# PSUM bank layout of the edge grouping phase: rank counts, the bucket iota operand and the transposed edge features

A Trainium2 kernel in raw Bass, reviewed for correctness before it was run.

## The reference

~~~python
import numpy as np
import jax
import jax.numpy as jnp
def _softmax(x, axis=-1):
    return jax.nn.softmax(x, axis=axis)
def _gelu(x):
    return jax.nn.gelu(x, approximate=True)
def _silu(x):
    return jax.nn.silu(x)
def _sigmoid(x):
    return jax.nn.sigmoid(x)
def _layernorm(x, axis=-1, eps=1e-05):
    m = jnp.mean(x, axis=axis, keepdims=True)
    v = jnp.var(x, axis=axis, keepdims=True)
    return (x - m) / jnp.sqrt(v + eps)
def _scatter_add(tgt, idx, src, axis=0):
    return tgt.at[idx].add(src)
def _segment_sum(src, seg, n):
    return jax.ops.segment_sum(src, seg, n)
kernel_name = 'mk_gnn_preln_d1_gnn_r8_da88e5'
def setup_inputs(seed: int=0):
    np.random.seed(seed)
    _w = jnp.asarray
    def _rec_inputs():
        import jax
        import jax.numpy as jnp
        _gk = jax.random.key(seed)
        x = -0.000202 + 1 * jax.random.normal(jax.random.fold_in(_gk, 1), (12500, 128), jnp.float32)
        _s = jax.random.randint(jax.random.fold_in(_gk, 2), (200000,), 0, 12500, jnp.int32)
        _d = jax.random.randint(jax.random.fold_in(_gk, 3), (200000,), 0, 12500, jnp.int32)
        _loop = jnp.arange(12500, dtype=jnp.int32)
        src = jnp.concatenate([_s, _d, _loop])
        dst = jnp.concatenate([_d, _s, _loop])
        _o = jnp.argsort(dst, stable=True)
        src = src[_o]
        dst = dst[_o]
        edge_attr_64 = -5.3897e-05 + 0.999841 * jax.random.normal(jax.random.fold_in(_gk, 11), (412500, 64), jnp.float32)
        return (x, src, dst, edge_attr_64)
    x, src, dst, edge_attr_64 = _rec_inputs()
    def _L0_gnn_setup():
        import jax, jax.numpy as jnp
        import numpy as np
        N, E, D, DE, H = (6250, 50000, 128, 64, 8)
        EPS = 1e-05
        SLOPE = 0.2
        key = jax.random.key(seed)
        ks = jax.random.split(key, 16)
        def lin(k, fan_in, fan_out):
            return (jax.random.normal(k, (fan_in, fan_out), jnp.float32) / np.sqrt(fan_in)).astype(jnp.float32)
        return {'node_features': jax.random.normal(ks[0], (N, D), jnp.float32), 'edge_features': jax.random.normal(ks[1], (E, DE), jnp.float32), 'Wn': lin(ks[2], D, D), 'bn': jnp.zeros((D,), jnp.float32), 'Wq': lin(ks[3], D, D), 'bq': jnp.zeros((D,), jnp.float32), 'Wk': lin(ks[4], D, D), 'bk': jnp.zeros((D,), jnp.float32), 'Wv': lin(ks[5], D, D), 'bv': jnp.zeros((D,), jnp.float32), 'We': lin(ks[6], DE, D), 'be': jnp.zeros((D,), jnp.float32), 'A1': lin(ks[7], 3 * D, D), 'b1': jnp.zeros((D,), jnp.float32), 'A2': lin(ks[8], D, H), 'b2': jnp.zeros((H,), jnp.float32), 'gamma': jnp.ones((D,), jnp.float32), 'beta': jnp.zeros((D,), jnp.float32), 'edge_index': jax.random.randint(ks[9], (2, E), 0, N, dtype=jnp.int32)}
    _L0_gnn_all = _L0_gnn_setup()
    _L0_gnn_in = {k: v for k, v in _L0_gnn_all.items() if k in ('Wn', 'bn', 'Wq', 'bq', 'Wk', 'bk', 'Wv', 'bv', 'We', 'be', 'A1', 'b1', 'A2', 'b2', 'gamma', 'beta')}
    del _L0_gnn_all
    return {'x': x, 'src': src, 'dst': dst, 'edge_attr_64': edge_attr_64, 'L0_gnn_Wn': _L0_gnn_in['Wn'], 'L0_gnn_bn': _L0_gnn_in['bn'], 'L0_gnn_Wq': _L0_gnn_in['Wq'], 'L0_gnn_bq': _L0_gnn_in['bq'], 'L0_gnn_Wk': _L0_gnn_in['Wk'], 'L0_gnn_bk': _L0_gnn_in['bk'], 'L0_gnn_Wv': _L0_gnn_in['Wv'], 'L0_gnn_bv': _L0_gnn_in['bv'], 'L0_gnn_We': _L0_gnn_in['We'], 'L0_gnn_be': _L0_gnn_in['be'], 'L0_gnn_A1': _L0_gnn_in['A1'], 'L0_gnn_b1': _L0_gnn_in['b1'], 'L0_gnn_A2': _L0_gnn_in['A2'], 'L0_gnn_b2': _L0_gnn_in['b2'], 'L0_gnn_gamma': _L0_gnn_in['gamma'], 'L0_gnn_beta': _L0_gnn_in['beta']}
def reference(x, src, dst, edge_attr_64, L0_gnn_Wn, L0_gnn_bn, L0_gnn_Wq, L0_gnn_bq, L0_gnn_Wk, L0_gnn_bk, L0_gnn_Wv, L0_gnn_bv, L0_gnn_We, L0_gnn_be, L0_gnn_A1, L0_gnn_b1, L0_gnn_A2, L0_gnn_b2, L0_gnn_gamma, L0_gnn_beta):
    import jax
    import jax.numpy as jnp
    def _L0_gnn_ref(node_features, edge_features, Wn, bn, Wq, bq, Wk, bk, Wv, bv, We, be, A1, b1, A2, b2, gamma, beta, edge_index):
        import jax, jax.numpy as jnp
        import numpy as np
        N, E, D, DE, H = (6250, 50000, 128, 64, 8)
        EPS = 1e-05
        SLOPE = 0.2
        num_nodes = node_features.shape[0]
        h = node_features @ Wn + bn
        q = node_features @ Wq + bq
        k = node_features @ Wk + bk
        v = node_features @ Wv + bv
        eh = edge_features @ We + be
        src, tgt = (edge_index[0], edge_index[1])
        attn_in = jnp.concatenate([q[src], k[tgt], eh], axis=-1)
        hmid = jax.nn.leaky_relu(attn_in @ A1 + b1, SLOPE)
        scores = jax.nn.leaky_relu(hmid @ A2 + b2, SLOPE)
        w = jax.nn.softmax(scores.mean(axis=-1), axis=0)
        out = jax.ops.segment_sum(w[:, None] * v[tgt], src, num_segments=num_nodes)
        y = h + out
        mu = y.mean(axis=-1, keepdims=True)
        var = y.var(axis=-1, keepdims=True)
        return gamma * (y - mu) / jnp.sqrt(var + EPS) + beta
    edge_index = jnp.stack([src, dst])
    h = jnp.maximum(_layernorm(x, axis=-1), 0.0)
    x = x + _L0_gnn_ref(h, edge_attr_64, L0_gnn_Wn, L0_gnn_bn, L0_gnn_Wq, L0_gnn_bq, L0_gnn_Wk, L0_gnn_bk, L0_gnn_Wv, L0_gnn_bv, L0_gnn_We, L0_gnn_be, L0_gnn_A1, L0_gnn_b1, L0_gnn_A2, L0_gnn_b2, L0_gnn_gamma, L0_gnn_beta, edge_index)
    return x
_drawn_inputs = setup_inputs
def setup_inputs(seed=0):
    import zlib
    import numpy as np
    out = dict(_drawn_inputs(seed))
    spreads = {'L0_gnn_bn': (0.0, 0.1),
     'L0_gnn_bq': (0.0, 0.8),
     'L0_gnn_bk': (0.0, 0.8),
     'L0_gnn_bv': (0.0, 2.0),
     'L0_gnn_be': (0.0, 0.8),
     'L0_gnn_b1': (0.0, 0.8),
     'L0_gnn_b2': (0.0, 0.8),
     'L0_gnn_gamma': (1.0, 0.2),
     'L0_gnn_beta': (0.0, 0.1)}
    factors = {'edge_attr_64': 48.162,
     'L0_gnn_Wq': 54.797,
     'L0_gnn_Wk': 8.0,
     'L0_gnn_Wv': 64.0,
     'L0_gnn_We': 55.587,
     'L0_gnn_A1': 55.174,
     'L0_gnn_A2': 55.423}
    for name, (base, spread) in spreads.items():
        noise = np.random.default_rng([zlib.crc32(name.encode()), seed]).standard_normal(out[name].shape)
        drawn = base * np.exp(spread * noise) if base else spread * noise
        out[name] = jnp.asarray(drawn.astype(out[name].dtype))
    for name, factor in factors.items():
        out[name] = (out[name] * factor).astype(out[name].dtype)
    return out
~~~

## The kernel before

This version failed with a data race:

~~~text
PsumBankConflict: PSUM bank conflict (core 0): PE WRITE(ps_rank) and the earlier DVE READ(ps_rank) both use PSUM bank 7, partitions 0-31, and nothing orders them: the earlier instruction is DVE instruction #479 and engine PE is only synchronized with DVE instructions through #477. Two engines may not access one 2048-byte PSUM bank within the same 32-partition quadrant at the same time, reads included and whether or not their bytes overlap (here partitions 0-127 on DVE and 0-127 on PE): the bank is one single-ported RAM per partition and the hardware does not arbitrate. On trn2 the NEFF runs to completion and NRT reports TRAINIUM_NC_ERROR_TYPE_PSUM_COLLISION (NRT_EXEC_COMPLETED_WITH_ERR, code 1004), a colliding read can return corrupted data and a colliding Activation or DVE write is mostly dropped; measured for every pairing of a PE write, an Activation read or write and a DVE read or write in one block, clean across quadrants and across banks. Order the two with a semaphore wait, or put them on different banks. (neuron-cc's scheduler fences such pairs, in a pass concourse does not run; Tile serializes the accesses to each PSUM bank.)
Prior Instruction I-5609 : DVE TensorTensor out=[dt.bfloat16@hot_set+1584:[[3168, 128], [1, 792]]] in=[dt.float32@ps_rank_set+396:[[512, 128], [0, 8], [1, 99]], dt.bfloat16@bkt_all_set+16:[[3224, 128], [1, 8], [0, 99]]] op=AluOpType.is_equal  update:S[hot_ready]++1
[cut]
~~~

Parts that the change does not touch are left out, as marked.

~~~python
from contextlib import ExitStack
import concourse.bass as bass
from concourse import mybir
P = 128
PER = 8
GE = P * PER
UNROLL = 4
COPIES = 4
HALF = PER // 2
WIN = 64
EPS = 1e-5
SLOPE = 0.2
PIECES = 2
PART = 18
CHUNKS = PIECES * PART
UNIT = 4
UNITS = CHUNKS // UNIT
CAP = PART * P
FILLED = 14
TAIL = PART - FILLED
EARLY = 96
PAIR = 2 * UNITS
RING = 6
SEG = 64
AHEAD = 2
ALU = mybir.AluOpType
ACT = mybir.ActivationFunctionType
# ... lines 28 to 30 left out
AX_X = mybir.AxisListType.X
AX_XY = mybir.AxisListType.XY
RMAX = bass.bass_isa.ReduceOp.max
RADD = bass.bass_isa.ReduceOp.add
def run_steps(eng, first, loop_from, loop_to, last, step):
    assert (loop_to + 1 - loop_from) % UNROLL == 0
    for s in range(first, loop_from):
# ... lines 38 to 52 left out
def gnn_layer(nc, x, src, dst, edge, Wn, bn, Wq, bq, Wk, bk, Wv, bv, We, be, A1, b1, A2, b2,
              gamma, beta, out):
    N, D = x.shape
    E, DE = edge.shape
    H = A2.shape[1]
    assert D == P and DE == P // 2 and WIN + DE == P
    FULL = E // GE
    LAST = FULL
    NG = FULL + 1
    TAIL0 = E - GE
    AGAIN = FULL * GE - TAIL0
    TR = N // P
    NREM = N - TR * P
    NT = TR + 1
    NPAD = NT * P
    NBK = NT + 1
    ROWS = NBK * CAP
    RW = 272
    U0 = D + 1
    ZROWS = -(-(N + P) // P) * P
    CH = -(-NG // P)
    NU = NT * UNITS
    assert E % GE and N % P and NT % 2 == 0 and PAIR % RING == 0
    q_tab = nc.dram_tensor("q_tab", [NPAD, D], F32).ap()
    kv_tab = nc.dram_tensor("kv_tab", [NPAD, 2 * D], F32).ap()
    CUT = UNROLL * (NG // (PIECES * UNROLL)) + AHEAD
    slots_tab = [nc.dram_tensor(f"slots{h}", [ROWS, RW], F32).ap() for h in range(PIECES)]
    acc = [nc.dram_tensor(f"acc{r}", [ZROWS, D], F32).ap() for r in range(COPIES)]
# ... lines 81 to 85 left out
    with ExitStack() as ctx:
        def sb(name, shape, dt=F32):
            return ctx.enter_context(nc.sbuf_tensor(name, shape, dt))
        def sem(name):
            return ctx.enter_context(nc.semaphore(name))
# ... lines 91 to 117 left out
        NB = 4
        NSTEP = TR // NB
        assert TR % NB == 1
        with ExitStack() as st:
            def tmp(name, shape, dt=F32):
                return st.enter_context(nc.sbuf_tensor(name, shape, dt))
            def psum(name, shape):
                return st.enter_context(nc.psum_tensor(name, shape, F32))
# ... lines 126 to 183 left out
            N_FILLED = 13
            N_MADE = N_FILLED + 10
            N_READY = 12
            ON_DVE = NB - 1
            LOADS = 16
            FIRST_LOADS = 7
            LOOP_END = 16
# ... lines 191 to 197 left out
            with nc.Block() as block:
                @block.gpsimd
                def _(pool):
# ... lines 201 to 207 left out
                    nc.gpsimd.memset(dump[:], 0.0).then_inc(made, 1)
                    nc.gpsimd.memset(ones_b[:], 1.0).then_inc(made, 1)
                    nc.gpsimd.memset(ones_f[:], 1.0).then_inc(made, 1)
                    nc.gpsimd.memset(win[:], 0.0).then_inc(made, 1)
# ... lines 212 to 214 left out
                    nc.gpsimd.affine_select(out=ident[:], in_=ident[:], compare_op=ALU.not_equal, fill=1.0,
                                            base=0, pattern=[[-1, P]], channel_multiplier=1).then_inc(made, 1)
                    nc.gpsimd.affine_select(out=tri_f[:], in_=tri_f[:], compare_op=ALU.is_gt, fill=0.0,
                                            base=0, pattern=[[1, P]], channel_multiplier=-1).then_inc(made, 1)
                    nc.gpsimd.affine_select(out=lower[:], in_=lower[:], compare_op=ALU.is_gt, fill=0.0,
                                            base=0, pattern=[[1, PER], [-1, PER]], channel_multiplier=0).then_inc(made, 1)
                    nc.gpsimd.affine_select(out=tail_mask[:], in_=tail_mask[:], compare_op=ALU.is_ge, fill=0.0,
                                            base=-AGAIN, pattern=[[1, PER]], channel_multiplier=PER).then_inc(made, 1)
                    nc.gpsimd.affine_select(out=dump[:], in_=dump[:], compare_op=ALU.is_ge, fill=float(NT),
                                            base=-AGAIN, pattern=[[1, PER]], channel_multiplier=PER).then_inc(made, 1)
                    nc.gpsimd.iota(part_i[:, 0:1], [[0, 1]], base=0, channel_multiplier=1).then_inc(made, 1)
                    nc.gpsimd.iota(part_i[:, 1:2], [[0, 1]], base=N, channel_multiplier=1).then_inc(made, 1)
                    nc.gpsimd.iota(iota_i[:], [[1, P]], base=0, channel_multiplier=0).then_inc(made, 1)
                    nc.gpsimd.iota(start_i[:], [[CAP, NBK]], base=0, channel_multiplier=0).then_inc(made, 1)
                    nc.gpsimd.iota(slot_of_i[:], [[P, PART]], base=0, channel_multiplier=1).then_inc(made, 1)
                    def add_bias(s, u):
                        pool.wait_ge(raw_ready, s + 1)
# ... lines 232 to 302 left out
                def _(pe):
# ... lines 304 to 306 left out
                    pe.transpose(ps_w[:, 0, P:2 * P], wk[:], ident[:])
                    pe.transpose(ps_w[:, 0, 2 * P:2 * P + DE], we[:], ident[0:DE, 0:DE]).then_inc(w_turned, 1)
                    pe.wait_ge(w_copied, 4)
                    pe.matmul(ps_w[:, 1, 0:P], wqT[:], a1[:, 0, :], start=True, stop=True)
# ... lines 311 to 317 left out
                    def turn(s, u):
# ... lines 319 to 321 left out
                        for k in range(tiles(s)):
                            last = pe.transpose(ps_t[:, u % 2, k * P:(k + 1) * P], xn[:, u % 2, k, :], ident[:])
                        last.then_inc(turned, 1)
                    def project(s, u):
                        pe.wait_ge(hT_ready, s + 1)
# ... lines 327 to 342 left out
                    for c in range(CH):
                        pe.matmul(ps_w[:, 0, c * P:(c + 1) * P], dmin[:, c:c + 1].to_broadcast([P, P]), ident[:],
                                  start=True, stop=True)
                        last = pe.matmul(ps_w[:, 1, c * P:(c + 1) * P], dspan[:, c:c + 1].to_broadcast([P, P]), ident[:],
                                         start=True, stop=True)
                    last.then_inc(span_turned, 1)
                @block.scalar
                def _(act):
# ... lines 351 to 371 left out
                    def copy_last(s, u):
                        act.wait_ge(m_ready, (s + 1) * NB)
                        if at_least(s, 2):
                            act.wait_ge(pool_tab_ready, (s - 1) * 2)
                        nc.scalar.activation(raw[:, u % 2, :], ps_m[:, NB - 1, :], ACT.Copy).then_inc(raw_ready, 1)
                    def step(s, u):
                        if upto_last(s + 1):
# ... lines 379 to 387 left out
                def _(dve):
# ... lines 389 to 416 left out
                    def turned_weights():
                        dve.wait_ge(w_turned, 1)
                        nc.vector.tensor_copy(wqT[:], ps_w[:, 0, 0:P]).then_inc(w_copied, 1)
                        nc.vector.tensor_copy(wkT[:], ps_w[:, 0, P:2 * P]).then_inc(w_copied, 1)
                        nc.vector.tensor_copy(weT[:, 0, :], ps_w[:, 0, 2 * P:2 * P + DE]).then_inc(w_copied, 1)
                        nc.vector.tensor_copy(weT[:, 1, :], ps_w[:, 0, 2 * P:2 * P + DE]).then_inc(w_copied, 1)
                    def constants():
                        dve.wait_ge(made, N_MADE)
                        nc.vector.tensor_copy(part[:, 0:2], part_i[:, 0:2]).then_inc(ready, 1)
                        nc.vector.tensor_scalar(part[0:WIN, 2:3], part_i[0:WIN, 0:1], 0.0, None, ALU.add).then_inc(ready, 1)
                        nc.vector.tensor_scalar(part[WIN:P, 2:3], part_i[WIN:P, 0:1], -float(WIN), None, ALU.add).then_inc(ready, 1)
                        nc.vector.tensor_copy(iota_f[:], iota_i[:]).then_inc(ready, 1)
                        nc.vector.tensor_copy(start_f[:], start_i[:]).then_inc(ready, 1)
                        nc.vector.tensor_copy(slot_of[:], slot_of_i[:]).then_inc(ready, 1)
                        nc.vector.tensor_copy(ident_b[:], ident[:]).then_inc(ready, 1)
                        nc.vector.tensor_copy(before_b[:], tri_f[:]).then_inc(ready, 1)
                    def weights_of():
                        dve.wait_ge(w_made, 1)
# ... lines 435 to 469 left out
                    dve.wait_ge(span_found, 2 * CH)
                    nc.vector.tensor_scalar(dmin[:], dmin[:], float(N - WIN), None, ALU.min).then_inc(span_chain, 1)
                    dve.wait_ge(span_chain, 1)
                    nc.vector.tensor_tensor(dspan[:], dmax[:], dmin[:], ALU.subtract).then_inc(span_chain, 1)
# ... lines 474 to 477 left out
                    dve.wait_ge(span_chain, 5)
                    nc.vector.tensor_scalar(local_i[:], span[:], float(WIN - 1), None, ALU.is_le).then_inc(span_chain, 1)
        def group_edges(s):
            return TAIL0 if known(s) and s == LAST else s * GE
# ... lines 482 to 491 left out
        LOOPS_END = UNROLL * (LAST // UNROLL)
# ... lines 493 to 496 left out
        with ExitStack() as st:
            def tmp(name, shape, dt=F32):
                return st.enter_context(nc.sbuf_tensor(name, shape, dt))
            def psum(name, shape):
                return st.enter_context(nc.psum_tensor(name, shape, F32))
# ... lines 502 to 508 left out
            even = tmp("even", [P, UNROLL, HALF, P])
            odd = tmp("odd", [P, UNROLL, HALF, P])
            hot = tmp("hot", [P, UNROLL, PER, NBK], BF16)
            held = tmp("held", [P, PER, NBK + PER])
            alike = tmp("alike", [P, PER, PER])
            base = tmp("base", [P, NBK])
            full = tmp("full", [P, NBK])
            slot_f = tmp("slot_f", [P, UNROLL, PER])
            slot_i = tmp("slot_i", [P, UNROLL, PER], I32)
            rows = tmp("rows", [P, UNROLL, PER, RW])
            limit = tmp("limit", [P, PER])
            least = tmp("least", [P, 4])
            ps_e = psum("ps_e", [P, 2, HALF, P])
            ps_rel = psum("ps_rel", [P, HALF, P])
            ps_row = psum("ps_row", [P, HALF, 2, 2 * D])
            ps_rank = psum("ps_rank", [P, 512])
            index_in = sem("index_in")
            emptied = [sem(f"emptied{h}") for h in range(PIECES)]
            early_seen = sem("early_seen")
            edges_in = [sem(f"edges_in{u}") for u in range(UNROLL)]
            win_in = [sem(f"win_in{u}") for u in range(UNROLL)]
            padded = sem("padded")
            iota_there = sem("iota_there")
            index_chain = sem("index_chain")
            edge_turned = sem("edge_turned")
            rel_ready = sem("rel_ready")
            rel_spread = sem("rel_spread")
            feats_ready = sem("feats_ready")
            onehot_ready = sem("onehot_ready")
            hot_ready = sem("hot_ready")
            rank_made = sem("rank_made")
            full_ready = sem("full_ready")
            based = sem("based")
            held_ready = sem("held_ready")
            alike_ready = sem("alike_ready")
            slot_chain = sem("slot_chain")
            slot_ready = sem("slot_ready")
            limit_ready = sem("limit_ready")
            row_made = sem("row_made")
            row_done = sem("row_done")
            lo_done = sem("lo_done")
            base_set = sem("base_set")
            ok_chain = sem("ok_chain")
            scattered = [sem(f"scattered{u}") for u in range(UNROLL)]
            NSEG = -(-NG // SEG)
            IOTA0 = 4 * NBK
            assert IOTA0 + NBK <= 512
            with nc.Block() as block:
                @block.sync
                def _(sp):
                    def load_indices(c):
                        g0, g1 = SEG * c, min(SEG * (c + 1), FULL)
                        if c:
                            sp.wait_ge(index_in, 32 * c)
                        for there, here in ((src, src_all), (dst, dst_all)):
                            sp.dma_start(here[:, g0:g1, :], there[g0 * GE:g1 * GE].rearrange("(g p j) -> p g j", p=P, j=PER)
# ... lines 565 to 578 left out
                    def load(s, u):
# ... lines 580 to 584 left out
                        row = sp.value_load(base_i[0:1, bass.ds(s, 1)], min_val=0, max_val=N - WIN)
                        sp.dma_start(win[WIN:P, u, 0, :], kv_tab[bass.ds(row, WIN), :]).then_inc(win_in[u], 16)
                        sp.dma_start(win[0:WIN, u, 1, :], kv_tab[bass.ds(row, WIN), :]).then_inc(win_in[u], 16)
                    flag = sp.value_load(local_i[0:1, 0:1], min_val=0, max_val=1)
                    with sp.If(flag):
# ... lines 590 to 631 left out
                        one_by_one(CUT - AHEAD, CUT - AHEAD + UNROLL, lambda s, u: scatter(s, u, 0 if s < CUT else 1))
                        looped(pool, CUT - AHEAD + UNROLL, LOOPS_END, lambda s, u: scatter(s, u, 1))
                        one_by_one(LOOPS_END, NG, lambda s, u: scatter(s, u, 1))
                        for u in range(UNROLL):
                            pool.wait_ge(scattered[u], 16 * PER * ((NG + UNROLL - 1 - u) // UNROLL))
                @block.tensor
                def _(pe):
                    def turn(s, u):
                        pe.wait_ge(edges_in[u], count(s, u, 16))
                        if at_least(s, 2):
                            pe.wait_ge(feats_ready, s * 2 - 2)
                        for k in range(HALF):
                            last = pe.transpose(ps_e[:, u % 2, k, :], edges[:, u, 2 * k:2 * k + 2, :].rearrange("p j f -> p (j f)"),
                                                ident[:])
                        last.then_inc(edge_turned, 1)
                    def spread(s, u):
                        pe.wait_ge(rel_ready, s + 1)
                        if at_least(s, 1):
                            pe.wait_ge(onehot_ready, s * 2)
                        for k in range(HALF):
                            for x, (p0, p1) in enumerate(((0, WIN), (WIN, P))):
                                last = pe.matmul(ps_rel[p0:p1, k, :],
                                                 rel[:, u, k, x:x + 1].to_broadcast([P, WIN]),
                                                 ident_b[:], start=True, stop=True)
                        last.then_inc(rel_spread, 1)
                    def rank(s, u):
                        pe.wait_ge(hot_ready, s + 1)
                        if at_least(s, 2):
                            pe.wait_ge(based, s - 1)
                        c = u % 2 * 2 * NBK
                        for j in range(PER):
                            pe.matmul(ps_rank[:, c:c + NBK], before_b[:], hot[:, u, j, :], start=(j == 0), stop=False,
                                      skip_group_check=True)
                        for j in range(PER):
                            last = pe.matmul(ps_rank[:, c + NBK:c + 2 * NBK], ones_b[:], hot[:, u, j, :], start=False,
                                             stop=(j == PER - 1), skip_group_check=True)
                        last.then_inc(rank_made, 1)
                    def prepare(s, u):
                        turn(s, u)
                        spread(s, u)
                        rank(s, u)
                    def make_rows(s, u, k):
                        if k == 0:
                            pe.wait_ge(feats_ready, s * 2 + 2)
                            pe.wait_ge(onehot_ready, s * 2 + 2)
                            pe.wait_ge(win_in[u], count(s, u, 32))
                        if at_least(s, 1):
                            pe.wait_ge(row_done, s * HALF - (HALF - 1 - k))
                        pe.matmul(ps_row[:, k, 0, :], even[:, u, k, :], win[:, u, 0, :], start=True, stop=True)
                        pe.matmul(ps_row[:, k, 1, :], odd[:, u, k, :], win[:, u, 1, :], start=True, stop=True
                                  ).then_inc(row_made, 1)
                    def step(s, u):
                        if in_group(s, AHEAD):
                            prepare(s + AHEAD, (u + AHEAD) % UNROLL)
                        for k in range(HALF):
                            make_rows(s, u, k)
                    flag = pe.value_load(local_i[0:1, 0:1], min_val=0, max_val=1)
                    with pe.If(flag):
                        pe.wait_ge(iota_there, 1)
                        for s in range(AHEAD):
                            prepare(s, s)
                        group_steps(pe, step)
                @block.scalar
                def _(act):
                    def copy_rel(s, u):
                        act.wait_ge(hot_ready, s + 1)
                        if at_least(s, UNROLL):
                            act.wait_ge(rel_spread, s - (UNROLL - 1))
                        nc.scalar.activation(rel[:, u, :, :], rel_all[:, bass.ds(s, 1), :, :].rearrange("p a k x -> p (a k) x"),
                                             ACT.Copy).then_inc(rel_ready, 1)
                    def copy_feats(s, u):
                        act.wait_ge(edge_turned, s + 1)
                        if at_least(s, UNROLL):
                            act.wait_ge(row_made, s * HALF - (UNROLL - 1) * HALF)
                        nc.scalar.activation(even[0:DE, u, :, :], ps_e[0:DE, u % 2, :, :], ACT.Copy).then_inc(feats_ready, 1)
                        nc.scalar.activation(odd[WIN:P, u, :, :], ps_e[WIN:P, u % 2, :, :], ACT.Copy).then_inc(feats_ready, 1)
                    def copy_rows(s, u):
                        if at_least(s, UNROLL):
                            act.wait_ge(scattered[u], count(s, u, 16 * PER, -UNROLL))
                        nc.scalar.activation(rows[:, u, :, D], src_all[:, bass.ds(s, 1), :].rearrange("p a j -> p (a j)"),
                                             ACT.Copy).then_inc(lo_done, 1)
                        for k in range(HALF):
                            act.wait_ge(row_made, s * HALF + (k + 1))
                            nc.scalar.activation(
                                rows[:, u, 2 * k:2 * k + 2, 0:2 * U0].rearrange("p j (a c) -> p j a c", a=2)[:, :, :, 0:D],
                                ps_row[:, k, :, :].rearrange("p j (a c) -> p j a c", a=2), ACT.Copy).then_inc(row_done, 1)
                    def step(s, u):
                        if in_group(s, AHEAD):
# ... lines 720 to 732 left out
                def _(dve):
# ... lines 734 to 751 left out
                    def one_hot(s, u):
                        dve.wait_ge(rel_spread, s + 1)
                        if at_least(s, UNROLL):
                            dve.wait_ge(row_made, s * HALF - (UNROLL - 1) * HALF)
                        nc.vector.tensor_scalar(even[WIN:P, u, :, :], ps_rel[WIN:P, :, :], part[WIN:P, 2:3], None,
                                                ALU.is_equal).then_inc(onehot_ready, 1)
                        nc.vector.tensor_scalar(odd[0:WIN, u, :, :], ps_rel[0:WIN, :, :], part[0:WIN, 2:3], None,
                                                ALU.is_equal).then_inc(onehot_ready, 1)
                    def buckets(s):
                        return bkt_all[:, bass.ds(s, 1), :].rearrange("p a j -> p (a j)")
                    def bucket(s, u):
                        nc.vector.tensor_tensor(hot[:, u, :, :],
                                                ps_rank[:, IOTA0:IOTA0 + NBK].rearrange("p (a b) -> p a b", a=1).to_broadcast([P, PER, NBK]),
                                                buckets(s).rearrange("p (j o) -> p j o", o=1).to_broadcast([P, PER, NBK]),
                                                ALU.is_equal).then_inc(hot_ready, 1)
                    def compare(s, u):
                        nc.vector.tensor_tensor(alike[:], buckets(s).rearrange("p (j o) -> p j o", o=1).to_broadcast([P, PER, PER]),
                                                buckets(s).rearrange("p (o j) -> p o j", o=1).to_broadcast([P, PER, PER]),
                                                ALU.is_equal).then_inc(alike_ready, 1)
                    def last_free(s, u):
                        nc.vector.tensor_scalar(limit[:], buckets(s), float(CAP), float(FILLED * P - 1), ALU.mult, ALU.add
                                                ).then_inc(limit_ready, 1)
                    def pick(s, u):
                        c = u % 2 * 2 * NBK
                        dve.wait_ge(rank_made, s + 1)
                        if at_least(s, 1):
                            dve.wait_ge(based, s)
                        nc.vector.tensor_tensor(full[:], ps_rank[:, c:c + NBK], base[:], ALU.add).then_inc(full_ready, 1)
                        dve.wait_ge(alike_ready, s + 1)
                        nc.vector.tensor_tensor(held[:, :, NBK:NBK + PER], alike[:], lower[:], ALU.mult).then_inc(held_ready, 1)
                        dve.wait_ge(full_ready, s + 1)
                        nc.vector.tensor_tensor(held[:, :, 0:NBK], full[:].rearrange("p (a b) -> p a b", a=1).to_broadcast([P, PER, NBK]),
                                                hot[:, u, :, :], ALU.mult).then_inc(held_ready, 1)
                        nc.vector.tensor_tensor(base[:], base[:], ps_rank[:, c + NBK:c + 2 * NBK], ALU.add).then_inc(based, 1)
                        dve.wait_ge(held_ready, s * 2 + 2)
                        nc.vector.tensor_reduce(slot_f[:, u, :], held[:], AX_X, ALU.add).then_inc(slot_chain, 1)
                    def slots(s, u, early):
                        if at_least(s, UNROLL):
                            dve.wait_ge(scattered[u], count(s, u, 16 * PER, -UNROLL))
                        dve.wait_ge(slot_chain, s + 1)
                        if early:
                            dve.wait_ge(limit_ready, s + 1)
                            nc.vector.tensor_tensor(slot_i[:, u, :], slot_f[:, u, :], limit[:], ALU.min).then_inc(slot_ready, 1)
# ... lines 795 to 797 left out
                    def count_early():
                        dve.wait_ge(based, EARLY + AHEAD)
                        nc.vector.tensor_tensor(cnt[:, :, 1], base[:], start_f[:], ALU.subtract).then_inc(early_seen, 1)
                        dve.wait_ge(early_seen, 1)
                        nc.vector.tensor_reduce(least[:, 3:4], cnt[:, 0:TR, 1], AX_X, ALU.max).then_inc(early_seen, 1)
                        dve.wait_ge(early_seen, 2)
                    def begin_piece(h):
                        nc.vector.tensor_copy(base[:], start_f[:]).then_inc(base_set, 1)
                        dve.wait_ge(base_set, h + 1)
                    def count_piece(h, groups):
                        dve.wait_ge(based, groups)
                        nc.vector.tensor_tensor(cnt[:, :, h], base[:], start_f[:], ALU.subtract).then_inc(ok_chain, 1)
                    def place(s, u, early):
                        one_hot(s, u)
# ... lines 812 to 814 left out
                        pick(s, u)
                        slots(s, u, early)
                    def step(s, u, early=False):
                        if in_group(s, AHEAD + 1):
                            bucket(s + AHEAD + 1, (u + AHEAD + 1) % UNROLL)
                        if in_group(s, AHEAD):
                            place(s + AHEAD, (u + AHEAD) % UNROLL, early)
                    flag = dve.value_load(local_i[0:1, 0:1], min_val=0, max_val=1)
                    with dve.If(flag):
                        nc.vector.tensor_copy(ps_rank[:, IOTA0:IOTA0 + NBK], iota_f[:, 0:NBK]).then_inc(iota_there, 1)
                        dve.wait_ge(iota_there, 1)
                        indices(0)
                        begin_piece(0)
                        for s in range(AHEAD + 1):
                            bucket(s, s)
                        for s in range(AHEAD):
                            place(s, s, True)
                        early_step = lambda s, u: step(s, u, True)
                        one_by_one(0, UNROLL, early_step)
                        done = UNROLL
# ... lines 835 to 897 left out
        with ExitStack() as st:
            def tmp(name, shape, dt=F32):
                return st.enter_context(nc.sbuf_tensor(name, shape, dt))
            def psum(name, shape):
                return st.enter_context(nc.psum_tensor(name, shape, F32))
# ... lines 903 to 919 left out
            VRING = 9
# ... lines 921 to 931 left out
            with ExitStack() as ps1:
                ps_lo = ps1.enter_context(nc.psum_tensor("ps_lo", [P, 2, UNIT, P], F32))
                ps_z = ps1.enter_context(nc.psum_tensor("ps_z", [P, 2, UNIT, P], F32))
                ps_s = ps1.enter_context(nc.psum_tensor("ps_s", [P, 2, 512], F32))
                ps_y = ps1.enter_context(nc.psum_tensor("ps_y", [P, 2, 512], F32))
# ... lines 937 to 962 left out
        with ExitStack() as st:
            def tmp(name, shape, dt=F32):
                return st.enter_context(nc.sbuf_tensor(name, shape, dt))
            def psum(name, shape):
                return st.enter_context(nc.psum_tensor(name, shape, F32))
# ... lines 968 to 977 left out
            with ExitStack() as s1:
                def tmp1(name, shape, dt=F32):
                    return s1.enter_context(nc.sbuf_tensor(name, shape, dt))
# ... lines 981 to 987 left out
            with ExitStack() as s2:
                def tmp2(name, shape, dt=F32):
                    return s2.enter_context(nc.sbuf_tensor(name, shape, dt))
# ... lines 991 to 1001 left out
            with ExitStack() as s3:
                def tmp3(name, shape, dt=F32):
                    return s3.enter_context(nc.sbuf_tensor(name, shape, dt))
# ... lines 1005 to 1012 left out
            with ExitStack() as ps2:
                sp_z = ps2.enter_context(nc.psum_tensor("sp_z", [P, 2, PER, P], F32))
                sp_e = ps2.enter_context(nc.psum_tensor("sp_e", [P, HALF, P], F32))
                sp_s = ps2.enter_context(nc.psum_tensor("sp_s", [P, 512], F32))
            with ExitStack() as ps2:
                sp_src = ps2.enter_context(nc.psum_tensor("sp_src", [P, PER, P], F32))
                sp_x = ps2.enter_context(nc.psum_tensor("sp_x", [P, PER, P], F32))
# ... lines 1020 to 1046 left out
        with nc.Block() as block:
# ... lines 1048 to 1130 left out
            def _(pool):
# ... lines 1132 to 1183 left out
                def with_gather():
# ... lines 1185 to 1189 left out
                    nc.gpsimd.affine_select(out=earlier[:], in_=earlier[:], compare_op=ALU.is_gt, fill=0.0,
                                            base=0, pattern=[[-1, P]], channel_multiplier=1).then_inc(sl_made, 1)
                    pool.wait_ge(sl_sums, 1)
                    nc.gpsimd.partition_all_reduce(sl_top[:, 1:2], sl_top[:, 0:1], P, RMAX).then_inc(sl_sums, 1)
# ... lines 1194 to 1203 left out
            def _(pe):
                def spread(i, k):
# ... lines 1206 to 1209 left out
                    for c in range(UNIT):
                        last = pe.matmul(ps_lo[:, k % 2, c, :], lo_b[:, k % 3, c:c + 1].to_broadcast([P, P]), ident_b[:],
                                         start=True, stop=True)
                    last.then_inc(lo_spread, 1)
                def make_z(i, k):
                    g, b = i * PAIR + k, k // UNITS % 2
# ... lines 1216 to 1227 left out
                def heads(i, k):
# ... lines 1229 to 1232 left out
                    for c in range(UNIT):
                        j = k % UNITS * UNIT + c
                        last = pe.matmul(ps_s[:, b, j * H:(j + 1) * H], mid[:, k % 2, c, :], a2[:], start=True, stop=True)
                    last.then_inc(s_ready, 1)
                def score_step(i, k):
                    if has(i, k + 2):
# ... lines 1239 to 1243 left out
                def sum_step(i, k):
# ... lines 1245 to 1250 left out
                    for c in range(UNIT):
                        last = pe.matmul(ps_y[:, b, 0:D], spot[:, k % 2, c, :], v_rows[:, k % VRING, c, 0:D],
                                         start=(k % UNITS == 0 and c == 0), stop=(k % UNITS == UNITS - 1 and c == UNIT - 1),
                                         skip_group_check=True)
                    last.then_inc(y_part, 1)
                def with_slots():
                    spread(0, 0)
# ... lines 1258 to 1261 left out
                def turn1(s, u):
# ... lines 1263 to 1265 left out
                    for k in range(HALF):
                        last = pe.transpose(sp_e[:, k, :], sl_edges[:, u, 2 * k:2 * k + 2, :].rearrange("p j f -> p (j f)"), ident[:])
                    last.then_inc(sl_turned, 1)
                def z1(s, u):
                    pe.wait_ge(sl_edgeT, s + 1)
# ... lines 1271 to 1273 left out
                    for b in range(2):
# ... lines 1275 to 1278 left out
                        for k in range(HALF):
                            pe.matmul(sp_z[:, u % 2, HALF * b + k, :], kv_rows[:, u, 2 * k + b, D:2 * D], ident[:],
                                      start=False, stop=False, skip_group_check=True)
                            last = pe.matmul(sp_z[:, u % 2, HALF * b + k, :], sl_q[:, u, 2 * k + b, :], ident[:],
                                             start=False, stop=(k == HALF - 1), skip_group_check=True)
                        last.then_inc(sl_z, 1)
                def heads1(s, u):
                    pe.wait_ge(sl_mid_ready, s * 2 + 2)
                    if at_least(s, 1):
                        pe.wait_ge(sl_scored, s * 3 - 2)
                    for b in range(2):
                        for k in range(HALF):
                            j = 2 * k + b
                            last = pe.matmul(sp_s[:, j * H:(j + 1) * H], sl_mid[:, u % 2, HALF * b + k, :], a2[:], start=True, stop=True)
                    last.then_inc(sl_s, 1)
                def step1(s, u):
                    if in_group(s, 1):
# ... lines 1296 to 1298 left out
                def spread_src(s, u):
                    pe.wait_ge(src_float, s + 1)
                    for b in range(2):
                        if at_least(s, 1):
                            pe.wait_ge(counted, s * 2 - (1 - b))
                        for j in range(HALF * b, HALF * (b + 1)):
                            last = pe.matmul(sp_src[:, j, :], src_f[:, u, j:j + 1].to_broadcast([P, P]), ident[:], start=True, stop=True)
                        last.then_inc(src_spread, 1)
                def combine(s, u):
                    for b in range(2):
# ... lines 1309 to 1312 left out
                        for j in range(HALF * b, HALF * (b + 1)):
                            last = pe.matmul(sp_x[:, j, :], same[:, u % 2, j, :], w_rows[:, u % 2, j, :], start=True, stop=True)
                        last.then_inc(x_made, 1)
                def step2(s, u):
                    if in_group(s, 1):
# ... lines 1318 to 1326 left out
            def _(act):
                def scale(i, k):
# ... lines 1329 to 1332 left out
                    if past(i, k - 2):
                        act.wait_ge(mid_ready, g - 1)
                    nc.scalar.activation(low[:, k % 2, :, :], ps_z[:, k % 2, :, :], ACT.Copy, scale=SLOPE).then_inc(low_ready, 1)
                def root(i, k):
                    if k % UNITS != 4 or not past(i, k - UNITS):
# ... lines 1338 to 1365 left out
                def copy_edges(s, u):
                    act.wait_ge(sl_turned, s + 1)
                    if at_least(s, 2):
                        act.wait_ge(sl_z, s * 2 - 2)
                    nc.scalar.activation(edgeT[:, u % 2, :, :], sp_e[:], ACT.Copy).then_inc(sl_edgeT, 1)
                def scale1(s, u):
                    for b in range(2):
# ... lines 1373 to 1382 left out
                def prepare2(s, u):
                    act.wait_ge(i_in[u], count(s, u, 32))
                    if at_least(s, UNROLL):
                        act.wait_ge(row_chain, s * 3 - (3 * UNROLL - 3))
                        act.wait_ge(src_spread, s * 2 - (2 * UNROLL - 2))
                        act.wait_ge(weighed, s * 2 - (2 * UNROLL - 2))
                    nc.scalar.activation(src_f[:, u, :], src_i[:, u, :], ACT.Copy).then_inc(src_float, 1)
                    nc.scalar.activation(w_now[:, u, :], sl_weight[:, bass.ds(s * PER, PER)], ACT.Copy).then_inc(w_ready, 1)
                def weigh2(s, u):
                    act.wait_ge(w_ready, s + 1)
# ... lines 1393 to 1399 left out
                def copy_sums(s, u):
                    for b in range(2):
# ... lines 1402 to 1404 left out
                        h0, h1 = HALF * b, HALF * (b + 1)
                        nc.scalar.activation(summed[:, u, h0:h1, :], sp_x[:, h0:h1, :], ACT.Copy).then_inc(x_copied, 1)
                def step2(s, u):
                    if in_group(s, 1):
# ... lines 1409 to 1628 left out
NAMES = ["x", "src", "dst", "edge_attr_64"] + ["L0_gnn_" + n for n in (
    "Wn", "bn", "Wq", "bq", "Wk", "bk", "Wv", "bv", "We", "be", "A1", "b1", "A2", "b2", "gamma", "beta")]
def kernel(**inputs):
# ... lines 1632 to 1636 left out
    for name in NAMES:
        a = np.ascontiguousarray(inputs[name])
        arrays[name + "_dram"] = a
        args.append(nc.dram_tensor(name + "_dram", a.shape, mybir.dt.from_np(a.dtype), kind="ExternalInput").ap())
    shape = arrays["x_dram"].shape
    args.append(nc.dram_tensor("out_dram", shape, F32, kind="ExternalOutput").ap())
# ... lines 1643 to 1646 left out
~~~

## The change

The edge phase counts bucket ranks on the Tensor engine while the Vector engine builds the next one-hot bucket matrices. The change gives each parity of group its own 2 KiB bank of `ps_rank`, and lets `bucket` compare against `iota_f` in SBUF instead of a copy of the iota kept in that PSUM tensor. The extra bank comes from `ps_e`, which goes from two buffers to one. `turn` therefore waits for the feature copies of the group directly before it. The semaphore and offset that served the PSUM iota are removed.

~~~diff
--- before.py
+++ after.py
@@ -517,19 +517,18 @@
             slot_i = tmp("slot_i", [P, UNROLL, PER], I32)
             rows = tmp("rows", [P, UNROLL, PER, RW])
             limit = tmp("limit", [P, PER])
             least = tmp("least", [P, 4])
-            ps_e = psum("ps_e", [P, 2, HALF, P])
+            ps_e = psum("ps_e", [P, HALF, P])
             ps_rel = psum("ps_rel", [P, HALF, P])
             ps_row = psum("ps_row", [P, HALF, 2, 2 * D])
-            ps_rank = psum("ps_rank", [P, 512])
+            ps_rank = psum("ps_rank", [P, 2, 512])
             index_in = sem("index_in")
             emptied = [sem(f"emptied{h}") for h in range(PIECES)]
             early_seen = sem("early_seen")
             edges_in = [sem(f"edges_in{u}") for u in range(UNROLL)]
             win_in = [sem(f"win_in{u}") for u in range(UNROLL)]
             padded = sem("padded")
-            iota_there = sem("iota_there")
             index_chain = sem("index_chain")
             edge_turned = sem("edge_turned")
             rel_ready = sem("rel_ready")
             rel_spread = sem("rel_spread")
@@ -550,10 +549,8 @@
             base_set = sem("base_set")
             ok_chain = sem("ok_chain")
             scattered = [sem(f"scattered{u}") for u in range(UNROLL)]
             NSEG = -(-NG // SEG)
-            IOTA0 = 4 * NBK
-            assert IOTA0 + NBK <= 512
             with nc.Block() as block:
                 @block.sync
                 def _(sp):
                     def load_indices(c):
@@ -637,12 +634,12 @@
                 @block.tensor
                 def _(pe):
                     def turn(s, u):
                         pe.wait_ge(edges_in[u], count(s, u, 16))
-                        if at_least(s, 2):
-                            pe.wait_ge(feats_ready, s * 2 - 2)
+                        if at_least(s, 1):
+                            pe.wait_ge(feats_ready, s * 2)
                         for k in range(HALF):
-                            last = pe.transpose(ps_e[:, u % 2, k, :], edges[:, u, 2 * k:2 * k + 2, :].rearrange("p j f -> p (j f)"),
+                            last = pe.transpose(ps_e[:, k, :], edges[:, u, 2 * k:2 * k + 2, :].rearrange("p j f -> p (j f)"),
                                                 ident[:])
                         last.then_inc(edge_turned, 1)
                     def spread(s, u):
                         pe.wait_ge(rel_ready, s + 1)
@@ -657,14 +654,13 @@
                     def rank(s, u):
                         pe.wait_ge(hot_ready, s + 1)
                         if at_least(s, 2):
                             pe.wait_ge(based, s - 1)
-                        c = u % 2 * 2 * NBK
                         for j in range(PER):
-                            pe.matmul(ps_rank[:, c:c + NBK], before_b[:], hot[:, u, j, :], start=(j == 0), stop=False,
+                            pe.matmul(ps_rank[:, u % 2, 0:NBK], before_b[:], hot[:, u, j, :], start=(j == 0), stop=False,
                                       skip_group_check=True)
                         for j in range(PER):
-                            last = pe.matmul(ps_rank[:, c + NBK:c + 2 * NBK], ones_b[:], hot[:, u, j, :], start=False,
+                            last = pe.matmul(ps_rank[:, u % 2, NBK:2 * NBK], ones_b[:], hot[:, u, j, :], start=False,
                                              stop=(j == PER - 1), skip_group_check=True)
                         last.then_inc(rank_made, 1)
                     def prepare(s, u):
                         turn(s, u)
@@ -686,9 +682,8 @@
                         for k in range(HALF):
                             make_rows(s, u, k)
                     flag = pe.value_load(local_i[0:1, 0:1], min_val=0, max_val=1)
                     with pe.If(flag):
-                        pe.wait_ge(iota_there, 1)
                         for s in range(AHEAD):
                             prepare(s, s)
                         group_steps(pe, step)
                 @block.scalar
@@ -702,10 +697,10 @@
                     def copy_feats(s, u):
                         act.wait_ge(edge_turned, s + 1)
                         if at_least(s, UNROLL):
                             act.wait_ge(row_made, s * HALF - (UNROLL - 1) * HALF)
-                        nc.scalar.activation(even[0:DE, u, :, :], ps_e[0:DE, u % 2, :, :], ACT.Copy).then_inc(feats_ready, 1)
-                        nc.scalar.activation(odd[WIN:P, u, :, :], ps_e[WIN:P, u % 2, :, :], ACT.Copy).then_inc(feats_ready, 1)
+                        nc.scalar.activation(even[0:DE, u, :, :], ps_e[0:DE, :, :], ACT.Copy).then_inc(feats_ready, 1)
+                        nc.scalar.activation(odd[WIN:P, u, :, :], ps_e[WIN:P, :, :], ACT.Copy).then_inc(feats_ready, 1)
                     def copy_rows(s, u):
                         if at_least(s, UNROLL):
                             act.wait_ge(scattered[u], count(s, u, 16 * PER, -UNROLL))
                         nc.scalar.activation(rows[:, u, :, D], src_all[:, bass.ds(s, 1), :].rearrange("p a j -> p (a j)"),
@@ -760,9 +755,9 @@
                     def buckets(s):
                         return bkt_all[:, bass.ds(s, 1), :].rearrange("p a j -> p (a j)")
                     def bucket(s, u):
                         nc.vector.tensor_tensor(hot[:, u, :, :],
-                                                ps_rank[:, IOTA0:IOTA0 + NBK].rearrange("p (a b) -> p a b", a=1).to_broadcast([P, PER, NBK]),
+                                                iota_f[:, 0:NBK].rearrange("p (a b) -> p a b", a=1).to_broadcast([P, PER, NBK]),
                                                 buckets(s).rearrange("p (j o) -> p j o", o=1).to_broadcast([P, PER, NBK]),
                                                 ALU.is_equal).then_inc(hot_ready, 1)
                     def compare(s, u):
                         nc.vector.tensor_tensor(alike[:], buckets(s).rearrange("p (j o) -> p j o", o=1).to_broadcast([P, PER, PER]),
@@ -771,19 +766,18 @@
                     def last_free(s, u):
                         nc.vector.tensor_scalar(limit[:], buckets(s), float(CAP), float(FILLED * P - 1), ALU.mult, ALU.add
                                                 ).then_inc(limit_ready, 1)
                     def pick(s, u):
-                        c = u % 2 * 2 * NBK
                         dve.wait_ge(rank_made, s + 1)
                         if at_least(s, 1):
                             dve.wait_ge(based, s)
-                        nc.vector.tensor_tensor(full[:], ps_rank[:, c:c + NBK], base[:], ALU.add).then_inc(full_ready, 1)
+                        nc.vector.tensor_tensor(full[:], ps_rank[:, u % 2, 0:NBK], base[:], ALU.add).then_inc(full_ready, 1)
                         dve.wait_ge(alike_ready, s + 1)
                         nc.vector.tensor_tensor(held[:, :, NBK:NBK + PER], alike[:], lower[:], ALU.mult).then_inc(held_ready, 1)
                         dve.wait_ge(full_ready, s + 1)
                         nc.vector.tensor_tensor(held[:, :, 0:NBK], full[:].rearrange("p (a b) -> p a b", a=1).to_broadcast([P, PER, NBK]),
                                                 hot[:, u, :, :], ALU.mult).then_inc(held_ready, 1)
-                        nc.vector.tensor_tensor(base[:], base[:], ps_rank[:, c + NBK:c + 2 * NBK], ALU.add).then_inc(based, 1)
+                        nc.vector.tensor_tensor(base[:], base[:], ps_rank[:, u % 2, NBK:2 * NBK], ALU.add).then_inc(based, 1)
                         dve.wait_ge(held_ready, s * 2 + 2)
                         nc.vector.tensor_reduce(slot_f[:, u, :], held[:], AX_X, ALU.add).then_inc(slot_chain, 1)
                     def slots(s, u, early):
                         if at_least(s, UNROLL):
@@ -820,10 +814,8 @@
                         if in_group(s, AHEAD):
                             place(s + AHEAD, (u + AHEAD) % UNROLL, early)
                     flag = dve.value_load(local_i[0:1, 0:1], min_val=0, max_val=1)
                     with dve.If(flag):
-                        nc.vector.tensor_copy(ps_rank[:, IOTA0:IOTA0 + NBK], iota_f[:, 0:NBK]).then_inc(iota_there, 1)
-                        dve.wait_ge(iota_there, 1)
                         indices(0)
                         begin_piece(0)
                         for s in range(AHEAD + 1):
                             bucket(s, s)
~~~

## The check

The check is the build for the chip, then a run in the instruction-level simulator with its race detector on. The run must end, and the outputs must be finite and agree with the reference within bounds. The ways it can end:

A. it passes
B. a data race: two accesses to the same memory (SBUF, PSUM or DRAM) that nothing orders, a PSUM bank conflict among them
C. a semaphore race: a wait that different increments can meet, or an increment or clear that is not ordered with a wait and can change what the wait sees
D. deadlock or hang: instructions wait on each other for ever, whether the build finds the cycle, the simulator stops, or the run times out
E. NaN or inf turns up in an output or on the way
F. wrong values: finite, but they differ from the reference by more than the check allows
G. a read of memory that was never written or still holds another tile's data, or an access out of bounds
H. the build refuses the kernel: no space, an operand or instruction that the hardware rules do not allow, or a check of the builder such as low-precision accumulation
I. the chip stops the program with an error

## The review, before the run

The numbers used are N = 12500, NT = 98, NBK = 99, E = 412500, FULL = 402 and NG = 403.

**PSUM space.** `ps_e` [P, 4, 128] fp32 is 2048 bytes, one bank. `ps_rel` is one bank, `ps_row` [P, 4, 2, 256] is four, and `ps_rank` [P, 2, 512] is two. The total is exactly eight, and every tensor starts on a bank boundary.

**`ps_rank`, the reported conflict.** The failing read was `bucket(1)`, which fetched the iota from the bank that `rank(0)` writes. `bucket` now reads `iota_f[:, 0:NBK]` and touches no PSUM.

The old layout had a second hazard: `pick(s-1)` could read the one bank while `rank(s)` wrote it. Now `rank(s)` writes bank `u % 2`. Since u = s mod 4, that is the parity of s.

For s >= 2 it waits `pe.wait_ge(based, s - 1)`, which is `pick(s-2)`, the last user of that bank. The `based` increment sits on the second PSUM read of `pick`. The first read is closed earlier by `dve.wait_ge(full_ready, s + 1)`. `pick(s)` waits `rank_made >= s + 1`, and that increment is on the last matmul. A concurrent `pick(s-1)` is on the other bank.

**Written bits.** `start=(j == 0)` clears the whole bank, but the bank now holds a single group. The ones-matmuls to columns 99..197 use `start=False`; they find clear bits, overwrite once and then add. This agrees with the zero region in the Trainium skill's "PSUM — Partial Sum Buffer" page.

**`ps_e`, now single.** `turn(s)` waits `feats_ready >= s * 2` for s >= 1. `copy_feats` increments twice per group, so 2s means both half-partition reads of group s-1 are finished. `copy_feats(s)` waits `edge_turned >= s + 1`. The shapes [64, 4, 128] match on both sides.

**Deadlock from the tighter wait.** This deserves the least trust, because the body of the Activation `step` is left out.
- PE step s starts with `turn(s+2)`, which needs `copy_feats(s+1)`. That copy should run in Activation step s-1, under its opening `if in_group(s, AHEAD)`.
- Before it, Activation needs `copy_rows(s-2)`, whose matmuls PE issued in step s-2. It also needs `copy_rel(s+1)`, which waits `hot_ready >= s + 2`.
- `bucket(s+1)` opens DVE step s-2, after `place(s-1)`. That needs `rank(s-1)`, issued in PE step s-3.
- Every dependence points backwards, so there is no cycle.

**`hot`.** `bucket(s+3)` reuses the slot of group s-1. DVE has already passed `rank_made >= s` and the `held_ready` wait in `pick(s-1)`, so both readers are finished.

**`ps_rel`, `ps_row`, `even` and `odd`.** `spread(s)` waits `onehot_ready >= 2s`. `make_rows(s, k)` waits `row_done >= 4(s-1) + k + 1`, one bank per k. Both writers of `even` and `odd` wait `row_made >= 4(s-3)`, so `make_rows(s-4)` is complete. All are safe and unchanged.

**Removed names.** `iota_there`, `IOTA0` and both `c` locals have no remaining use in the shown code. The PE wait on `iota_there` protected only the PSUM iota. Entry to the phase is ordered by the previous block's end, on which the unguarded `value_load(local_i...)` of every engine already relies.

**`iota_f`.** The removed copy read the same slice in this block, so the tensor is live and written. The iota is 128 wide and 99 columns are used. Both SBUF inputs of the compare span all 128 partitions, so they start in the same quadrant. Bucket numbers up to 98 are exact in bf16, so `hot` keeps its values.

**Semaphore values.** `feats_ready` has one producer and reaches at most 806. `s * 2` is already used as a wait value in `spread`, so it also works with a loop register.

**Remaining risk.** The earlier run stopped in the prologue of this phase, so later code was not exercised by that version. Parts of it are not visible.

Chances: A 0.80, B 0.07, C 0.01, D 0.03, E 0.01, F 0.04, G 0.01, H 0.02, I 0.01.

Forecast: A

## The result

The version failed with a data race.

~~~text
RaceCondition: Single-core race (core 0)
WRITE(limit) without proper synchronization with prior op READ(limit) which is DVE instruction #488, but this WRITE is only synchronized with DVE instructions through #487.
Prior Instruction I-5616 : DVE TensorTensor wait:S[limit_ready]>=1 out=[dt.int32@slot_i_set:[[32, 128], [1, 8]]] in=[dt.float32@slot_f_set:[[32, 128], [1, 8]], dt.float32@limit_set:[[8, 128], [1, 8]]] op=AluOpType.min  update:S[slot_ready]++1
Current Instruction I-5621 : DVE TensorScalarPtr out=[dt.float32@limit_set:[[8, 128], [1, 8]]] in=[dt.bfloat16@bkt_all_set+8:[[3224, 128], [1, 8]], 2304, 1791] op0=AluOpType.mult reverse0=False op1=AluOpType.add reverse1=False apply_transpose=False is_tensor_scalar_addr=False is_scalar_tensor_tensor=False is_tensor_tensor_scan=False negate_second_output=False  update:S[limit_ready]++1
~~~

## The repair

A later version passed the same check. Against the failing version:

~~~diff
--- before.py
+++ after.py
@@ -758,18 +758,20 @@
                         nc.vector.tensor_tensor(hot[:, u, :, :],
                                                 iota_f[:, 0:NBK].rearrange("p (a b) -> p a b", a=1).to_broadcast([P, PER, NBK]),
                                                 buckets(s).rearrange("p (j o) -> p j o", o=1).to_broadcast([P, PER, NBK]),
                                                 ALU.is_equal).then_inc(hot_ready, 1)
                     def compare(s, u):
                         nc.vector.tensor_tensor(alike[:], buckets(s).rearrange("p (j o) -> p j o", o=1).to_broadcast([P, PER, PER]),
                                                 buckets(s).rearrange("p (o j) -> p o j", o=1).to_broadcast([P, PER, PER]),
                                                 ALU.is_equal).then_inc(alike_ready, 1)
                     def last_free(s, u):
+                        if at_least(s, 1):
+                            dve.wait_ge(slot_ready, s)
                         nc.vector.tensor_scalar(limit[:], buckets(s), float(CAP), float(FILLED * P - 1), ALU.mult, ALU.add
                                                 ).then_inc(limit_ready, 1)
                     def pick(s, u):
                         dve.wait_ge(rank_made, s + 1)
                         if at_least(s, 1):
                             dve.wait_ge(based, s)
                         nc.vector.tensor_tensor(full[:], ps_rank[:, u % 2, 0:NBK], base[:], ALU.add).then_inc(full_ready, 1)
                         dve.wait_ge(alike_ready, s + 1)
                         nc.vector.tensor_tensor(held[:, :, NBK:NBK + PER], alike[:], lower[:], ALU.mult).then_inc(held_ready, 1)
@@ -790,18 +792,20 @@
                         nc.vector.tensor_scalar(slot_i[:, u, :], slot_f[:, u, :], float(ROWS - 1), None, ALU.min
                                                 ).then_inc(slot_ready, 1)
                     def count_early():
                         dve.wait_ge(based, EARLY + AHEAD)
                         nc.vector.tensor_tensor(cnt[:, :, 1], base[:], start_f[:], ALU.subtract).then_inc(early_seen, 1)
                         dve.wait_ge(early_seen, 1)
                         nc.vector.tensor_reduce(least[:, 3:4], cnt[:, 0:TR, 1], AX_X, ALU.max).then_inc(early_seen, 1)
                         dve.wait_ge(early_seen, 2)
                     def begin_piece(h):
+                        if h:
+                            dve.wait_ge(ok_chain, h)
                         nc.vector.tensor_copy(base[:], start_f[:]).then_inc(base_set, 1)
                         dve.wait_ge(base_set, h + 1)
                     def count_piece(h, groups):
                         dve.wait_ge(based, groups)
                         nc.vector.tensor_tensor(cnt[:, :, h], base[:], start_f[:], ALU.subtract).then_inc(ok_chain, 1)
                     def place(s, u, early):
                         one_hot(s, u)
                         compare(s, u)
                         if early:
~~~

## Which parts matter

Each of these was run through the same check:

- only the part of the repair at lines 767 to 767 (from `nc.vector.tensor_scalar(limit[:], buckets(s), float(CAP), float(FILLED`) of the failing version: failed with a data race ("RaceCondition: Single-core race (core 0) / WRITE(base) without proper synchronization with prior op READ(base) which is DVE instruction #2612, but this WRITE is only synchronized with DVE instructions through #2610. / Prior Instruction I-6448 : DVE TensorTensor wait:S[based]>=202 out=[dt.float32@cnt_set:[[198, 128], [2, 99]]] in=[dt.float32@base_set:[[99, 128], [1, 99]], dt.float32@start_f_set:[[99, 128], [1, 99]]] op=AluOpType.subtract  update:S[ok_chain]++1")
- only the part of the repair at lines 799 to 799 (from `nc.vector.tensor_copy(base[:], start_f[:]).then_inc(base_set, 1)`) of the failing version: failed with a data race, as before

## Why

**The fault.** `limit` is one `[P, PER]` buffer shared by all early groups. `last_free` rewrites it with no wait. `slots` reads it later in the same group, and before the next group's `last_free` no DVE wait in `one_hot` or `compare` covers that read.

- Writer: `nc.vector.tensor_scalar(limit[:], buckets(s), float(CAP), ...)`, which increments `limit_ready`.
- Reader: `nc.vector.tensor_tensor(slot_i[:, u, :], slot_f[:, u, :], limit[:], ALU.min).then_inc(slot_ready, 1)`.

The forward direction is ordered by `dve.wait_ge(limit_ready, s + 1)`. The return direction, read before the next write, has no such wait.

**Which trips.** The prior instruction waits `S[limit_ready]>=1` and writes `slot_i_set` at offset 0, so it is `slots(0)`. The current one reads `bkt_all_set+8`, which is 1 × PER, with immediates 2304 = 18 × 128 and 1791 = 14 × 128 − 1. It is `last_free(1)`.

**Why #487 and #488.** In the earlier message the read #479 writes `hot_set+1584` = 2 × 792, so it is `bucket(2)`. The change removes one DVE copy ahead of it, which would make it #478. `place(0)` then adds two instructions in `one_hot`, one in `compare`, one in `last_free` and five in `pick`, ending with the `tensor_reduce` at #487. The minimum in `slots(0)` is #488.

`slots(0)` waits `slot_chain >= 1`, which covers #487. The waits shown between #488 and `last_free(1)` are those of `one_hot(1)`. Its `rel_spread` wait leads back only to work before #487. So DVE counts as synchronized through #487.

The race lies in lines the change did not touch. The earlier version stopped first at the PSUM bank conflict.

**The repair.** Two added waits are both needed, and the runs of parts decide this.

- `dve.wait_ge(slot_ready, s)` in `last_free` orders the write behind `slots(s-1)`, since `slots` adds one to `slot_ready` per group on either branch. With this part alone the `limit` message is gone and a second race appears on `base`.
- `dve.wait_ge(ok_chain, h)` in `begin_piece` cures that one. The reported read waits `based>=202` and writes `cnt_set` at offset 0. CUT is 4 × (403 // 8) + 2 = 202, so it is `count_piece` for piece 0. It increments `ok_chain`. The excerpt does not print the writer; since the part that cures the race is in `begin_piece`, the writer is taken to be `begin_piece(1)`, which overwrote `base` without waiting for that read. The existing `dve.wait_ge(base_set, h + 1)` stands after the copy, so it orders the copy before later accesses and comes too late for the earlier read.
- With this second part alone, the run failed with a data race, as before.

Both waits are on the completion of the actual reader, so they supply the missing order and do not merely quiet the detector. Both increments come from earlier DVE instructions in program order, so no cycle arises.

**Unrelated.** The `ps_rank`, `ps_e` and `iota_f` lines of the change are innocent. The repair leaves them as they are, and the repaired version passes.

**Not settled.** The calls of `last_free` and `count_piece`, and the call of `begin_piece` for piece 1, are in left-out lines; their positions are inferred from the messages and the count.

## On a chip

No harm on a chip is shown. The Trainium skill's "VectorE: DVE Perf Modes" page measures stale data for a same-engine read after a write and says one intervening DVE op removed it; it measures no write after a read between two instructions. For `limit`, the code places at least two `one_hot` instructions and a `compare` between reader and writer, so visible damage looks unlikely, but that is an inference.

## The review in hindsight

The review forecast A and gave B 0.07. Its buffer walk covered the PSUM tensors, `hot`, `even`, `odd` and `iota_f`, and then moved on to semaphore values. `limit` is never mentioned, and neither is the reset of `base`. The risk line, "The earlier run stopped in the prologue of this phase, so later code was not exercised by that version", was the right warning, but the untouched DVE buffers `limit` and `base` were not traced from it.

The definitions shown were enough to suspect both races, although some of the calls are left out. `limit` is declared without an UNROLL dimension, `last_free` has no wait, and its reader increments `slot_ready`, which no shown DVE line waits on. The neighbours `full`, `held` and `alike` pass the same test: each reader is covered by a later `held_ready` or `slot_chain` wait before the next write. `limit` has no such wait. Likewise `begin_piece` writes `base` with no wait before it, although `count_piece` reads `base` on the same engine and no shown line waits on `ok_chain`. The review demanded explicit waits for same-engine reuse of `hot`, so it already used the right rule.

A smaller error: it called the reported read `bucket(1)`, whereas `hot_set+1584` is 2 × 792, which is `bucket(2)`.

Its findings on the changed PSUM lines held, since the repaired version keeps them and passes.

## What to carry to other kernels

When a run stopped early, clearing its reported fault may expose another one behind it, so check the unchanged code of that phase too. For each buffer without a rotation dimension, find the wait that orders the last reader of one trip before the next trip's write, also when both are on the same engine. A wait on a write's own completion, placed after that write, orders later accesses and does not hold the write back for earlier readers. Resets between loop pieces need the same check as the loop body.
